# Half-image load and store ring, weight signs moved to the vector engine with PE warm-up matmuls, and a re-ordered vector schedule

A Trainium2 kernel in raw Bass, reviewed for correctness before it was run.

## The reference

~~~python
import numpy as np
import jax
import jax.numpy as jnp
def _softmax(x, axis=-1):
    return jax.nn.softmax(x, axis=axis)
def _gelu(x):
    return jax.nn.gelu(x, approximate=True)
def _silu(x):
    return jax.nn.silu(x)
def _sigmoid(x):
    return jax.nn.sigmoid(x)
def _layernorm(x, axis=-1, eps=1e-05):
    m = jnp.mean(x, axis=axis, keepdims=True)
    v = jnp.var(x, axis=axis, keepdims=True)
    return (x - m) / jnp.sqrt(v + eps)
def _scatter_add(tgt, idx, src, axis=0):
    return tgt.at[idx].add(src)
def _segment_sum(src, seg, n):
    return jax.ops.segment_sum(src, seg, n)
kernel_name = 'mk_conv_preact_d1_conv_nchw256_r4_00f009'
def setup_inputs(seed: int=0):
    np.random.seed(seed)
    _w = jnp.asarray
    def _rec_inputs():
        import jax
        import jax.numpy as jnp
        _gk = jax.random.key(seed)
        x = -0.0002091 + 1 * jax.random.normal(jax.random.fold_in(_gk, 1), (32, 64, 56, 56), jnp.float32)
        return x
    x = _rec_inputs()
    def _L0_conv_setup():
        import jax, jax.numpy as jnp
        import numpy as np
        BOUND = 1.0
        key = jax.random.key(seed)
        kx, kw = jax.random.split(key)
        x = jax.random.normal(kx, (32, 64, 56, 56), dtype=jnp.float32)
        fan_in = 64 * 3 * 3
        fan_out = 64 * 3 * 3
        std = 2.0 * np.sqrt(2.0 / (fan_in + fan_out))
        W = jax.random.normal(kw, (64, 64, 3, 3), dtype=jnp.float32) * std
        return {'x': x, 'W': W}
    _L0_conv_all = _L0_conv_setup()
    _L0_conv_in = {k: v for k, v in _L0_conv_all.items() if k in ('W',)}
    del _L0_conv_all
    return {'x': x, 'L0_conv_W': _L0_conv_in['W']}
def reference(x, L0_conv_W):
    import jax
    import jax.numpy as jnp
    def _L0_conv_ref(x, W):
        import jax, jax.numpy as jnp
        import numpy as np
        BOUND = 1.0
        cw = jnp.clip(W, -BOUND, BOUND)
        bw = cw + jax.lax.stop_gradient(jnp.sign(W) - cw)
        out = jax.lax.conv_general_dilated(x, bw, window_strides=(1, 1), padding=((1, 1), (1, 1)), dimension_numbers=('NCHW', 'OIHW', 'NCHW'))
        return out
    def _gn(v, G=32, eps=1e-05):
        B_, C_, H_, W_ = v.shape
        g = v.reshape(B_, G, C_ // G, H_, W_)
        m = jnp.mean(g, axis=(2, 3, 4), keepdims=True)
        s = jnp.var(g, axis=(2, 3, 4), keepdims=True)
        return ((g - m) / jnp.sqrt(s + eps)).reshape(v.shape)
    def _ln_c(v, eps=1e-06):
        m = jnp.mean(v, axis=1, keepdims=True)
        s = jnp.var(v, axis=1, keepdims=True)
        return (v - m) / jnp.sqrt(s + eps)
    def _ln_t(v, eps=1e-05):
        m = jnp.mean(v, axis=-1, keepdims=True)
        s = jnp.var(v, axis=-1, keepdims=True)
        return (v - m) / jnp.sqrt(s + eps)
    def _to_tokens(v):
        B_, C_, H_, W_ = v.shape
        return v.reshape(B_, C_, H_ * W_).transpose(0, 2, 1)
    def _from_tokens(t, like):
        B_, C_, H_, W_ = like.shape
        return t.transpose(0, 2, 1).reshape(B_, C_, H_, W_)
    x = x + _L0_conv_ref(_gn(x), L0_conv_W)
    return x
_drawn_inputs = setup_inputs
def setup_inputs(seed=0):
    import zlib
    import numpy as np
    out = dict(_drawn_inputs(seed))
    spreads = {}
    factors = {}
    for name, (base, spread) in spreads.items():
        noise = np.random.default_rng([zlib.crc32(name.encode()), seed]).standard_normal(out[name].shape)
        drawn = base * np.exp(spread * noise) if base else spread * noise
        out[name] = jnp.asarray(drawn.astype(out[name].dtype))
    for name, factor in factors.items():
        out[name] = (out[name] * factor).astype(out[name].dtype)
    return out
~~~

## The kernel before

This version passed the check below.

~~~python
from contextlib import ExitStack
import concourse.bass as bass
from concourse import mybir
F32 = mybir.dt.float32
F16 = mybir.dt.float16
ALU = mybir.AluOpType
ACT = mybir.ActivationFunctionType
GROUPS = 32
EPS = 1e-5
SCALE = 2.0 ** 9
XRING = 4
TRING = 2
NRING = 2
def conv_preact_kernel(nc: bass.Bass, x: bass.AP, w: bass.AP, out: bass.AP):
    B, C, H, W = x.shape
    CO, _, KH, KW = w.shape
    assert 2 * C == 128 and CO == C and C // GROUPS == 2 and KH == KW == 3
    assert (C // GROUPS) * H * W * SCALE ** 2 < 65504.0 ** 2
    PAIRS = B // 2
    HW = H * W
    LEAD = 2
    PW = LEAD + W
    PHW = (H + 1) * PW
    BR = 8
    BN = BR * W
    NB = H // BR
    TAPS = KH * KW
    GR = [range(0, 2), range(2, 4), range(4, 6), range(6, 7)]
    NG = len(GR)
    assert BN <= 512 and H % BR == 0 and GR[-1][-1] == NB - 1
    assert PAIRS % XRING == 0 and PAIRS > XRING and XRING % TRING == 0 and TRING == NRING
    FIRST = [(0, 9), (9, 25), (25, 41), (41, 56)]
    REST = [(0, 28), (28, 56)]
    NF, NR = len(FIRST), len(REST)
    PIECE = 14
    def chunks(first):
        return FIRST if first else REST
    def chunks_done(pair, c):
        return (pair - 1) * NR + NF + c + 1
    def chunk_of_row(row, first):
        return next(c for c, (a, b) in enumerate(chunks(first)) if a <= row < b)
    x_pairs = x.rearrange("(n b) c h w -> n (b c) (h w)", b=2)
    out_pairs = out.rearrange("(n b) c h w -> n (b c) (h w)", b=2)
    with ExitStack() as ctx:
        def sb(name, shape, dt):
            return ctx.enter_context(nc.sbuf_tensor(name, shape, dt))
        def sem(name):
            return ctx.enter_context(nc.semaphore(name))
        xbuf = sb("xbuf", [128, XRING, HW], F32)
        xnorm = sb("xnorm", [128, NRING, HW], F32)
        halves = sb("halves", [128, TRING, 2, PHW], F16)
        w_raw = sb("w_raw", [CO, C * TAPS], F32)
        w_pos = sb("w_pos", [CO, C * TAPS], F32)
        w_neg = sb("w_neg", [CO, C * TAPS], F32)
        w_sign = sb("w_sign", [CO, TAPS, 2, C], F16)
        w_taps = sb("w_taps", [128, TAPS, CO], F16)
        ident = sb("ident", [CO, CO], F16)
        stats = sb("stats", [128, NB, 6], F32)
        own = sb("own", [128, 2], F32)
        other = sb("other", [128, 2], F32)
        half_mean, neg_mean, apart, within, square, var, std, inv, ratio, factor = [
            sb(name, [128, 1], F32) for name in
            ("half_mean", "neg_mean", "apart", "within", "square", "var", "std", "inv", "ratio", "factor")]
        coef = sb("coef", [128, XRING, 2], F32)
        zero = sb("zero", [128, 1], F32)
        warm = sb("warm", [128, 1], F32)
        psum = ctx.enter_context(nc.psum_tensor("psum", [128, 8, 512], F32))
        x0_loaded = [sem(f"x0_loaded{g}") for g in range(NG)]
        loaded = [sem(f"loaded{s}") for s in range(XRING)]
        stored = [sem(f"stored{s}") for s in range(XRING)]
        w_loaded = sem("w_loaded")
        w_step = sem("w_step")
        ident_step = sem("ident_step")
        zero_ready = sem("zero_ready")
        borders_ready = sem("borders_ready")
        w_turned = sem("w_turned")
        w_ready = sem("w_ready")
        blocks_ready = sem("blocks_ready")
        coef_step = sem("coef_step")
        var_ready = sem("var_ready")
        std_ready = sem("std_ready")
        coef_ready = sem("coef_ready")
        xnorm_ready = sem("xnorm_ready")
        hi_ready = sem("hi_ready")
        hi_a_ready = sem("hi_a_ready")
        lo_a_ready = sem("lo_a_ready")
        lo_b_ready = sem("lo_b_ready")
        conv_done = sem("conv_done")
        evacuated = sem("evacuated")
        def rows(t, a, b):
            return t[:, a * W:b * W].rearrange("p (h w) -> p h w", w=W)
        def inner(img, slot, lanes, a, b):
            v = halves[lanes, slot, img, :].rearrange("p (h w) -> p h w", w=PW)
            return v[:, a:b, LEAD:LEAD + W]
        LOW, HIGH, ALL = slice(0, 64), slice(64, 128), slice(0, 128)
        def loads_done(it, s):
            return 16 * (it + 1) if s else 16 * it
        block = ctx.enter_context(nc.Block())
        @block.sync
        def _(sp):
            for g, blocks in enumerate(GR):
                part = slice(blocks[0] * BN, (blocks[-1] + 1) * BN)
                sp.dma_start(xbuf[:, 0, part], x_pairs[0][:, part]).then_inc(x0_loaded[g], 16)
            for s in range(1, XRING):
                sp.dma_start(xbuf[:, s, :], x_pairs[s]).then_inc(loaded[s], 16)
            def store(it, s, parts):
                for groups in parts:
                    sp.wait_ge(evacuated, (it * XRING + s) * NG + groups[-1] + 1)
                    part = slice(GR[groups[0]][0] * BN, (GR[groups[-1]][-1] + 1) * BN)
                    sp.dma_start(out_pairs[it * XRING + s][:, part],
                                 xbuf[:, s, part]).then_inc(stored[s], 16)
            with sp.Fori(0, PAIRS // XRING - 1) as it:
                for s in range(XRING):
                    store(it, s, [range(0, 2), range(2, NG)])
                    sp.wait_ge(stored[s], (it + 1) * 32)
                    sp.dma_start(xbuf[:, s, :], x_pairs[(it + 1) * XRING + s]).then_inc(loaded[s], 16)
            last = PAIRS // XRING - 1
            for s in range(XRING):
                store(last, s, [range(g, g + 1) for g in range(NG)] if s == XRING - 1
                      else [range(0, 2), range(2, NG)])
            for s in range(XRING):
                n = NG if s == XRING - 1 else 2
                sp.wait_ge(stored[s], last * 32 + n * 16)
        @block.gpsimd
        def _(pool):
            nc.gpsimd.memset(ident[:], 0.0).then_inc(ident_step, 1)
            pool.wait_ge(ident_step, 1)
            nc.gpsimd.affine_select(out=ident[:], in_=ident[:], compare_op=ALU.not_equal, fill=1.0,
                                    base=0, pattern=[[-1, CO]], channel_multiplier=1).then_inc(ident_step, 1)
            fronts = halves[:].rearrange("p t i (h w) -> p (t i) h w", w=PW)[:, :, :, 0:LEAD]
            nc.gpsimd.memset(fronts, 0.0).then_inc(borders_ready, 1)
            pool.wait_ge(w_loaded, 16)
            nc.gpsimd.tensor_scalar(w_pos[:], w_raw[:], 0.0, None, ALU.is_gt).then_inc(w_step, 1)
            nc.gpsimd.tensor_scalar(w_neg[:], w_raw[:], 0.0, None, ALU.is_lt).then_inc(w_step, 1)
            pool.wait_ge(w_step, 2)
            for j in range(2):
                nc.gpsimd.tensor_tensor(w_sign[:, :, j, :],
                                        w_pos[:].rearrange("o (c t) -> o t c", t=TAPS),
                                        w_neg[:].rearrange("o (c t) -> o t c", t=TAPS),
                                        ALU.subtract).then_inc(w_step, 1)
            def lo_a(pair, slot, first):
                for c, (a, b) in enumerate(chunks(first)):
                    pool.wait_ge(hi_ready, c + 1 if first else chunks_done(pair, c))
                    piece = b - a if first else PIECE
                    for r in range(a, b, piece):
                        nc.gpsimd.tensor_tensor(inner(0, slot, LOW, r, r + piece),
                                                rows(xnorm[LOW, slot, :], r, r + piece),
                                                inner(1, slot, LOW, r, r + piece),
                                                ALU.subtract).then_inc(lo_a_ready, 1)
            lo_a(0, 0, True)
            lo_a(1, 1, False)
            with pool.Fori(1, PAIRS // TRING) as it:
                for s in range(TRING):
                    lo_a(it * TRING + s, s, False)
        PIECES = H // PIECE
        assert PIECES == NF and all(b % PIECE == 0 for _, b in REST)
        def pieces_done(pair, c, first):
            return c + 1 if first else pair * PIECES + REST[c][1] // PIECE
        @block.scalar
        def _(act):
            act.dma_start(w_raw[:], w.rearrange("o c h w -> o (c h w)")).then_inc(w_loaded, 16)
            def deviation(pair, s):
                act.wait_ge(var_ready, pair + 1)
                nc.scalar.activation(std[:], var[:], ACT.Sqrt,
                                     bias=zero[:]).then_inc(std_ready, 1)
            def normalise(pair, s, slot, a, b):
                nc.scalar.activation(xnorm[:, slot, a * W:b * W], xbuf[:, s, a * W:b * W], ACT.Identity,
                                     bias=coef[:, s, 1:2], scale=coef[:, s, 0:1]).then_inc(xnorm_ready, 1)
            def hi(slot, a, b):
                nc.scalar.copy(inner(1, slot, ALL, a, b),
                               rows(xnorm[:, slot, :], a, b)).then_inc(hi_ready, 1)
            def hi_a(slot, a, b):
                nc.scalar.copy(inner(0, slot, HIGH, a, b),
                               rows(xnorm[LOW, slot, :], a, b)).then_inc(hi_a_ready, 1)
            act.wait_ge(zero_ready, 1)
            nc.scalar.activation(warm[:], zero[:], ACT.Sqrt, bias=zero[:])
            act.wait_ge(w_turned, 1)
            nc.scalar.copy(w_taps[:, 0:8, :], psum[:, 0, :].rearrange("p (t o) -> p t o", o=CO)).then_inc(w_ready, 1)
            nc.scalar.copy(w_taps[:, 8, :], psum[:, 1, 0:CO]).then_inc(w_ready, 1)
            deviation(0, 0)
            act.wait_ge(coef_ready, 2)
            for c, (a, b) in enumerate(FIRST):
                normalise(0, 0, 0, a, b)
                act.wait_ge(xnorm_ready, c + 1)
                hi(0, a, b)
                hi_a(0, a, b)
            def pair_after(pair, s, slot, free):
                deviation(pair, s)
                act.wait_ge(coef_ready, 2 * (pair + 1))
                if free:
                    act.wait_ge(lo_b_ready, chunks_done(pair - NRING, NR - 1))
                for a, b in REST:
                    normalise(pair, s, slot, a, b)
                if free:
                    act.wait_ge(conv_done, (pair - TRING + 1) * NB)
                for c, (a, b) in enumerate(REST):
                    act.wait_ge(xnorm_ready, chunks_done(pair, c))
                    hi(slot, a, b)
                    hi_a(slot, a, b)
            deviation(1, 1)
            act.wait_ge(coef_ready, 4)
            for c, (a, b) in enumerate(REST):
                normalise(1, 1, 1, a, b)
                act.wait_ge(xnorm_ready, chunks_done(1, c))
                hi(1, a, b)
                hi_a(1, a, b)
            act.wait_ge(lo_b_ready, NF)
            pair_after(2, 2, 0, True)
            pair_after(3, 3, 1, True)
            with act.Fori(1, PAIRS // XRING) as it:
                for s in range(XRING):
                    pair_after(it * XRING + s, s, s % TRING, True)
        @block.vector
        def _(dve):
            nc.vector.memset(zero[:], 0.0).then_inc(zero_ready, 1)
            def block_stats(s, blocks):
                for n in blocks:
                    nc.vector.bn_stats(stats[:, n, :], xbuf[:, s, n * BN:(n + 1) * BN]).then_inc(blocks_ready, 1)
            STEPS = 10
            def wait_blocks(pair):
                dve.wait_ge(blocks_ready, (pair + 1) * NB)
            def aggregate():
                nc.vector.bn_aggr(own[:], stats[:]).then_inc(coef_step, 1)
            def swap(pair):
                dve.wait_ge(coef_step, pair * STEPS + 1)
                nc.vector.tensor_scalar(half_mean[:], own[:, 0:1], -0.5, None, ALU.mult).then_inc(coef_step, 1)
                nc.vector.stream_shuffle(other[:], own[:], [i ^ 1 for i in range(32)]).then_inc(coef_step, 1)
            def combine(pair):
                dve.wait_ge(coef_step, pair * STEPS + 3)
                nc.vector.tensor_scalar(apart[:], own[:, 0:1], other[:, 0:1], 0.5 / SCALE,
                                        ALU.subtract, ALU.mult).then_inc(coef_step, 1)
                nc.vector.tensor_scalar(within[:], own[:, 1:2], other[:, 1:2], 0.5 / SCALE ** 2,
                                        ALU.add, ALU.mult).then_inc(coef_step, 1)
                nc.vector.tensor_scalar(neg_mean[:], other[:, 0:1], -0.5, half_mean[:],
                                        ALU.mult, ALU.add).then_inc(coef_step, 1)
            def between(pair):
                dve.wait_ge(coef_step, pair * STEPS + 6)
                nc.vector.tensor_scalar(square[:], apart[:], apart[:], EPS / SCALE ** 2,
                                        ALU.mult, ALU.add).then_inc(coef_step, 1)
            def variance(pair):
                dve.wait_ge(coef_step, pair * STEPS + 7)
                nc.vector.tensor_tensor(var[:], within[:], square[:], ALU.add).then_inc(var_ready, 1)
            def inverse(pair):
                dve.wait_ge(std_ready, pair + 1)
                nc.vector.reciprocal(inv[:], std[:]).then_inc(coef_step, 1)
            def newton_a(pair):
                dve.wait_ge(coef_step, pair * STEPS + 8)
                nc.vector.tensor_scalar(ratio[:], var[:], inv[:], inv[:], ALU.mult, ALU.mult).then_inc(coef_step, 1)
            def newton_b(pair):
                dve.wait_ge(coef_step, pair * STEPS + 9)
                nc.vector.tensor_scalar(factor[:], ratio[:], -0.5, 1.5, ALU.mult, ALU.add).then_inc(coef_step, 1)
            def scale_and_bias(pair, s):
                dve.wait_ge(coef_step, pair * STEPS + 10)
                nc.vector.tensor_scalar(coef[:, s, 0:1], factor[:], inv[:], None, ALU.mult).then_inc(coef_ready, 1)
                nc.vector.tensor_scalar(coef[:, s, 1:2], factor[:], inv[:], neg_mean[:],
                                        ALU.mult, ALU.mult).then_inc(coef_ready, 1)
            def lo_b(pair, slot, c, first=False):
                a, b = chunks(first)[c]
                dve.wait_ge(hi_ready, c + 1 if first else chunks_done(pair, c))
                dve.wait_ge(lo_a_ready, pieces_done(pair, c, first))
                nc.vector.tensor_tensor(inner(1, slot, LOW, a, b), rows(xnorm[HIGH, slot, :], a, b),
                                        inner(1, slot, HIGH, a, b), ALU.subtract).then_inc(lo_b_ready, 1)
            def evacuate(pair, s, g):
                b0, n = GR[g][0], len(GR[g])
                dve.wait_ge(conv_done, pair * NB + b0 + n)
                x_part = xbuf[:, s, b0 * BN:(b0 + n) * BN].rearrange("p (n m) -> p n m", m=BN)
                nc.vector.scalar_tensor_tensor(x_part, psum[:, b0:b0 + n, 0:BN], 1.0 / SCALE, x_part,
                                               ALU.mult, ALU.add).then_inc(evacuated, 1)
            for g, blocks in enumerate(GR):
                dve.wait_ge(x0_loaded[g], 16)
                block_stats(0, blocks)
            wait_blocks(0)
            aggregate()
            swap(0)
            combine(0)
            between(0)
            variance(0)
            inverse(0)
            newton_a(0)
            newton_b(0)
            scale_and_bias(0, 0)
            dve.wait_ge(loaded[1], loads_done(0, 1))
            block_stats(1, range(0, 3))
            lo_b(0, 0, 0, True)
            block_stats(1, range(3, NB))
            wait_blocks(1)
            aggregate()
            swap(1)
            combine(1)
            between(1)
            variance(1)
            lo_b(0, 0, 1, True)
            inverse(1)
            dve.wait_ge(loaded[2], loads_done(0, 2))
            block_stats(2, range(0, 1))
            newton_a(1)
            lo_b(0, 0, 2, True)
            newton_b(1)
            block_stats(2, range(1, 2))
            scale_and_bias(1, 1)
            block_stats(2, range(2, 3))
            lo_b(0, 0, 3, True)
            def pair_step(it, s, more, most, ahead):
                pair = it * XRING + s
                slot2, slot3 = (s + 2) % XRING, (s + 3) % XRING
                if most:
                    block_stats(slot2, range(3, NB))
                    wait_blocks(pair + 2)
                evacuate(pair, s, 0)
                if most:
                    aggregate()
                if more:
                    lo_b(pair + 1, (s + 1) % TRING, 0)
                if most:
                    swap(pair + 2)
                evacuate(pair, s, 1)
                if most:
                    combine(pair + 2)
                if more:
                    lo_b(pair + 1, (s + 1) % TRING, 1)
                if most:
                    between(pair + 2)
                if ahead:
                    dve.wait_ge(loaded[slot3], loads_done(it + (s + 3) // XRING, slot3))
                    block_stats(slot3, range(0, 1))
                if most:
                    variance(pair + 2)
                evacuate(pair, s, 2)
                if most:
                    inverse(pair + 2)
                if ahead:
                    block_stats(slot3, range(1, 2))
                if most:
                    newton_a(pair + 2)
                if ahead:
                    block_stats(slot3, range(2, 3))
                if most:
                    newton_b(pair + 2)
                evacuate(pair, s, 3)
                if most:
                    scale_and_bias(pair + 2, slot2)
            with dve.Fori(0, PAIRS // XRING - 1) as it:
                for s in range(XRING):
                    pair_step(it, s, True, True, True)
            for s in range(XRING):
                pair_step(PAIRS // XRING - 1, s, s + 1 < XRING, s + 2 < XRING, s + 3 < XRING)
        @block.tensor
        def _(pe):
            pe.wait_ge(ident_step, 2)
            pe.wait_ge(w_step, 4)
            for t in range(TAPS):
                mm = pe.matmul(psum[:, t // 8, (t % 8) * CO:(t % 8 + 1) * CO],
                               w_sign[:, t, :, :].rearrange("o j c -> o (j c)"), ident[:],
                               start=True, stop=True)
            mm.then_inc(w_turned, 1)
            ORDER = sorted(range(TAPS), key=lambda t: abs(t // KW - 1))
            def convolve(pair, slot, first=False, banks_used=True):
                for n in range(NB):
                    last_row = min((n + 1) * BR, H - 1)
                    c = chunk_of_row(last_row, first)
                    if n == 0 or c != chunk_of_row(min(n * BR, H - 1), first):
                        done = c + 1 if first else chunks_done(pair, c)
                        pe.wait_ge(hi_a_ready, done)
                        pe.wait_ge(lo_a_ready, pieces_done(pair, c, first))
                        pe.wait_ge(lo_b_ready, done)
                    if banks_used and n in [g[0] for g in GR]:
                        g = [g[0] for g in GR].index(n)
                        pe.wait_ge(evacuated, (pair - 1) * NG + g + 1)
                    for k, t in enumerate(ORDER):
                        dy, dx = t // KW - 1, t % KW - 1
                        a, b = max(n * BR, -dy), min((n + 1) * BR, H - dy)
                        for img, cols in enumerate((LOW, HIGH)):
                            at = (a + dy) * PW + LEAD + dx
                            v = halves[:, slot, img, at:at + (b - a) * PW].rearrange("p (h w) -> p h w", w=PW)
                            mm = pe.matmul(psum[cols, n, (a - n * BR) * W:(b - n * BR) * W], w_taps[:, t, :],
                                           v[:, :, 0:W],
                                           start=(k == 0), stop=(k == TAPS - 1))
                    mm.then_inc(conv_done, 1)
            pe.wait_ge(w_ready, 2)
            pe.wait_ge(borders_ready, 1)
            convolve(0, 0, first=True, banks_used=False)
            convolve(1, 1)
            with pe.Fori(1, PAIRS // TRING) as it:
                for s in range(TRING):
                    convolve(it * TRING + s, s)
_INS = ["x", "L0_conv_W"]
def kernel(**inputs):
    import numpy as _np
    import concourse.bacc as _bacc
    from concourse import mybir as _mybir
    from concourse.bass_utils import run_bass_kernel_spmd as _run
    nc = _bacc.Bacc("TRN2", target_bir_lowering=False, num_devices=1)
    arrays, args = {}, []
    for name in _INS:
        a = _np.ascontiguousarray(inputs[name])
        arrays[f"in_{name}_dram"] = a
        args.append(nc.dram_tensor(f"in_{name}_dram", a.shape, _mybir.dt.from_np(a.dtype), kind="ExternalInput").ap())
    shape = tuple(inputs["x"].shape)
    args.append(nc.dram_tensor("out_0_dram", shape, _mybir.dt.float32, kind="ExternalOutput").ap())
    conv_preact_kernel(nc, *args)
    r = _run(nc, [arrays], core_ids=[0])
    return r.results[0]["out_0_dram"]
~~~

## The change

The change refills each `xbuf` slot in two halves, so the next image pair starts loading as soon as half of the old one is stored. The weight sign is computed on the vector engine in two instructions instead of on GpSimd, and ten dummy matmuls warm the PE clock before the convolution. The vector program now runs the statistics one pair further ahead, using `bn_stats` blocks to fill the gaps in the coefficient chain and between evacuations.

~~~diff
--- before.py
+++ after.py
@@ -10,8 +10,9 @@
 SCALE = 2.0 ** 9
 XRING = 4
 TRING = 2
 NRING = 2
+WARM_UP = 10
 def conv_preact_kernel(nc: bass.Bass, x: bass.AP, w: bass.AP, out: bass.AP):
     B, C, H, W = x.shape
     CO, _, KH, KW = w.shape
     assert 2 * C == 128 and CO == C and C // GROUPS == 2 and KH == KW == 3
@@ -26,8 +27,12 @@
     NB = H // BR
     TAPS = KH * KW
     GR = [range(0, 2), range(2, 4), range(4, 6), range(6, 7)]
     NG = len(GR)
+    PARTS = [range(0, 2), range(2, NG)]
+    NP = len(PARTS)
+    def part_of(groups):
+        return slice(GR[groups[0]][0] * BN, (GR[groups[-1]][-1] + 1) * BN)
     assert BN <= 512 and H % BR == 0 and GR[-1][-1] == NB - 1
     assert PAIRS % XRING == 0 and PAIRS > XRING and XRING % TRING == 0 and TRING == NRING
     FIRST = [(0, 9), (9, 25), (25, 41), (41, 56)]
     REST = [(0, 28), (28, 56)]
@@ -50,10 +55,9 @@
         xnorm = sb("xnorm", [128, NRING, HW], F32)
         halves = sb("halves", [128, TRING, 2, PHW], F16)
         w_raw = sb("w_raw", [CO, C * TAPS], F32)
         w_pos = sb("w_pos", [CO, C * TAPS], F32)
-        w_neg = sb("w_neg", [CO, C * TAPS], F32)
-        w_sign = sb("w_sign", [CO, TAPS, 2, C], F16)
+        w_sign = sb("w_sign", [CO, TAPS, C], F16)
         w_taps = sb("w_taps", [128, TAPS, CO], F16)
         ident = sb("ident", [CO, CO], F16)
         stats = sb("stats", [128, NB, 6], F32)
         own = sb("own", [128, 2], F32)
@@ -65,10 +69,11 @@
         zero = sb("zero", [128, 1], F32)
         warm = sb("warm", [128, 1], F32)
         psum = ctx.enter_context(nc.psum_tensor("psum", [128, 8, 512], F32))
         x0_loaded = [sem(f"x0_loaded{g}") for g in range(NG)]
-        loaded = [sem(f"loaded{s}") for s in range(XRING)]
-        stored = [sem(f"stored{s}") for s in range(XRING)]
+        loaded = [[sem(f"loaded{s}_{h}") for h in range(NP)] for s in range(XRING)]
+        stored = [[sem(f"stored{s}_{h}") for h in range(NP)] for s in range(XRING)]
+        last_stored = sem("last_stored")
         w_loaded = sem("w_loaded")
         w_step = sem("w_step")
         ident_step = sem("ident_step")
         zero_ready = sem("zero_ready")
@@ -97,48 +102,39 @@
             return 16 * (it + 1) if s else 16 * it
         block = ctx.enter_context(nc.Block())
         @block.sync
         def _(sp):
-            for g, blocks in enumerate(GR):
-                part = slice(blocks[0] * BN, (blocks[-1] + 1) * BN)
+            for g in range(NG):
+                part = part_of([g])
                 sp.dma_start(xbuf[:, 0, part], x_pairs[0][:, part]).then_inc(x0_loaded[g], 16)
             for s in range(1, XRING):
-                sp.dma_start(xbuf[:, s, :], x_pairs[s]).then_inc(loaded[s], 16)
-            def store(it, s, parts):
-                for groups in parts:
-                    sp.wait_ge(evacuated, (it * XRING + s) * NG + groups[-1] + 1)
-                    part = slice(GR[groups[0]][0] * BN, (GR[groups[-1]][-1] + 1) * BN)
-                    sp.dma_start(out_pairs[it * XRING + s][:, part],
-                                 xbuf[:, s, part]).then_inc(stored[s], 16)
+                for h, groups in enumerate(PARTS):
+                    part = part_of(groups)
+                    sp.dma_start(xbuf[:, s, part], x_pairs[s][:, part]).then_inc(loaded[s][h], 16)
+            def store(pair, s, groups, done):
+                sp.wait_ge(evacuated, pair * NG + groups[-1] + 1)
+                part = part_of(groups)
+                sp.dma_start(out_pairs[pair][:, part], xbuf[:, s, part]).then_inc(done, 16)
             with sp.Fori(0, PAIRS // XRING - 1) as it:
                 for s in range(XRING):
-                    store(it, s, [range(0, 2), range(2, NG)])
-                    sp.wait_ge(stored[s], (it + 1) * 32)
-                    sp.dma_start(xbuf[:, s, :], x_pairs[(it + 1) * XRING + s]).then_inc(loaded[s], 16)
-            last = PAIRS // XRING - 1
+                    pair = it * XRING + s
+                    for h, groups in enumerate(PARTS):
+                        store(pair, s, groups, stored[s][h])
+                        sp.wait_ge(stored[s][h], (it + 1) * 16)
+                        part = part_of(groups)
+                        sp.dma_start(xbuf[:, s, part], x_pairs[pair + XRING][:, part]).then_inc(loaded[s][h], 16)
             for s in range(XRING):
-                store(last, s, [range(g, g + 1) for g in range(NG)] if s == XRING - 1
-                      else [range(0, 2), range(2, NG)])
-            for s in range(XRING):
-                n = NG if s == XRING - 1 else 2
-                sp.wait_ge(stored[s], last * 32 + n * 16)
+                for groups in PARTS if s < XRING - 1 else [range(g, g + 1) for g in range(NG)]:
+                    store(PAIRS - XRING + s, s, groups, last_stored)
+            sp.wait_ge(last_stored, 16 * ((XRING - 1) * NP + NG))
         @block.gpsimd
         def _(pool):
             nc.gpsimd.memset(ident[:], 0.0).then_inc(ident_step, 1)
             pool.wait_ge(ident_step, 1)
             nc.gpsimd.affine_select(out=ident[:], in_=ident[:], compare_op=ALU.not_equal, fill=1.0,
                                     base=0, pattern=[[-1, CO]], channel_multiplier=1).then_inc(ident_step, 1)
             fronts = halves[:].rearrange("p t i (h w) -> p (t i) h w", w=PW)[:, :, :, 0:LEAD]
             nc.gpsimd.memset(fronts, 0.0).then_inc(borders_ready, 1)
-            pool.wait_ge(w_loaded, 16)
-            nc.gpsimd.tensor_scalar(w_pos[:], w_raw[:], 0.0, None, ALU.is_gt).then_inc(w_step, 1)
-            nc.gpsimd.tensor_scalar(w_neg[:], w_raw[:], 0.0, None, ALU.is_lt).then_inc(w_step, 1)
-            pool.wait_ge(w_step, 2)
-            for j in range(2):
-                nc.gpsimd.tensor_tensor(w_sign[:, :, j, :],
-                                        w_pos[:].rearrange("o (c t) -> o t c", t=TAPS),
-                                        w_neg[:].rearrange("o (c t) -> o t c", t=TAPS),
-                                        ALU.subtract).then_inc(w_step, 1)
             def lo_a(pair, slot, first):
                 for c, (a, b) in enumerate(chunks(first)):
                     pool.wait_ge(hi_ready, c + 1 if first else chunks_done(pair, c))
                     piece = b - a if first else PIECE
@@ -212,8 +208,14 @@
                     pair_after(it * XRING + s, s, s % TRING, True)
         @block.vector
         def _(dve):
             nc.vector.memset(zero[:], 0.0).then_inc(zero_ready, 1)
+            dve.wait_ge(w_loaded, 16)
+            nc.vector.tensor_scalar(w_pos[:], w_raw[:], 0.0, -1.0, ALU.is_gt, ALU.add).then_inc(w_step, 1)
+            dve.wait_ge(w_step, 1)
+            nc.vector.scalar_tensor_tensor(w_sign[:], w_raw[:].rearrange("o (c t) -> o t c", t=TAPS), 0.0,
+                                           w_pos[:].rearrange("o (c t) -> o t c", t=TAPS),
+                                           ALU.is_ge, ALU.add).then_inc(w_step, 1)
             def block_stats(s, blocks):
                 for n in blocks:
                     nc.vector.bn_stats(stats[:, n, :], xbuf[:, s, n * BN:(n + 1) * BN]).then_inc(blocks_ready, 1)
             STEPS = 10
@@ -278,82 +280,90 @@
             inverse(0)
             newton_a(0)
             newton_b(0)
             scale_and_bias(0, 0)
-            dve.wait_ge(loaded[1], loads_done(0, 1))
-            block_stats(1, range(0, 3))
+            def part_loaded(it, s, h):
+                dve.wait_ge(loaded[s][h], loads_done(it, s))
+            def stats_of(it, s, blocks):
+                for n in blocks:
+                    for h, groups in enumerate(PARTS):
+                        if n == GR[groups[0]][0]:
+                            part_loaded(it, s, h)
+                    block_stats(s, [n])
+            stats_of(0, 1, range(0, 3))
             lo_b(0, 0, 0, True)
-            block_stats(1, range(3, NB))
+            stats_of(0, 1, range(3, NB))
             wait_blocks(1)
             aggregate()
             swap(1)
             combine(1)
             between(1)
             variance(1)
             lo_b(0, 0, 1, True)
             inverse(1)
-            dve.wait_ge(loaded[2], loads_done(0, 2))
-            block_stats(2, range(0, 1))
+            stats_of(0, 2, range(0, 1))
             newton_a(1)
             lo_b(0, 0, 2, True)
             newton_b(1)
-            block_stats(2, range(1, 2))
+            stats_of(0, 2, range(1, 2))
             scale_and_bias(1, 1)
-            block_stats(2, range(2, 3))
+            stats_of(0, 2, range(2, 5))
             lo_b(0, 0, 3, True)
-            def pair_step(it, s, more, most, ahead):
+            stats_of(0, 2, range(5, NB))
+            wait_blocks(2)
+            def pair_step(it, s, lo, coefs, blocks):
                 pair = it * XRING + s
-                slot2, slot3 = (s + 2) % XRING, (s + 3) % XRING
-                if most:
-                    block_stats(slot2, range(3, NB))
-                    wait_blocks(pair + 2)
+                slot1, slot2, slot3 = (s + 1) % TRING, (s + 2) % XRING, (s + 3) % XRING
+                turn3 = it + (s + 3) // XRING
+                def after_next(step, *args):
+                    if coefs:
+                        step(*args)
+                def third(n):
+                    if blocks:
+                        stats_of(turn3, slot3, [n])
+                after_next(aggregate)
+                third(0)
+                after_next(swap, pair + 2)
+                third(1)
+                after_next(combine, pair + 2)
                 evacuate(pair, s, 0)
-                if most:
-                    aggregate()
-                if more:
-                    lo_b(pair + 1, (s + 1) % TRING, 0)
-                if most:
-                    swap(pair + 2)
+                after_next(between, pair + 2)
+                third(2)
+                after_next(variance, pair + 2)
+                if lo:
+                    lo_b(pair + 1, slot1, 0)
+                after_next(inverse, pair + 2)
                 evacuate(pair, s, 1)
-                if most:
-                    combine(pair + 2)
-                if more:
-                    lo_b(pair + 1, (s + 1) % TRING, 1)
-                if most:
-                    between(pair + 2)
-                if ahead:
-                    dve.wait_ge(loaded[slot3], loads_done(it + (s + 3) // XRING, slot3))
-                    block_stats(slot3, range(0, 1))
-                if most:
-                    variance(pair + 2)
+                after_next(newton_a, pair + 2)
+                third(3)
+                after_next(newton_b, pair + 2)
+                third(4)
+                after_next(scale_and_bias, pair + 2, slot2)
+                if lo:
+                    lo_b(pair + 1, slot1, 1)
                 evacuate(pair, s, 2)
-                if most:
-                    inverse(pair + 2)
-                if ahead:
-                    block_stats(slot3, range(1, 2))
-                if most:
-                    newton_a(pair + 2)
-                if ahead:
-                    block_stats(slot3, range(2, 3))
-                if most:
-                    newton_b(pair + 2)
+                third(5)
+                third(6)
+                if blocks:
+                    wait_blocks(pair + 3)
                 evacuate(pair, s, 3)
-                if most:
-                    scale_and_bias(pair + 2, slot2)
             with dve.Fori(0, PAIRS // XRING - 1) as it:
                 for s in range(XRING):
                     pair_step(it, s, True, True, True)
             for s in range(XRING):
                 pair_step(PAIRS // XRING - 1, s, s + 1 < XRING, s + 2 < XRING, s + 3 < XRING)
         @block.tensor
         def _(pe):
             pe.wait_ge(ident_step, 2)
-            pe.wait_ge(w_step, 4)
+            pe.wait_ge(w_step, 2)
             for t in range(TAPS):
-                mm = pe.matmul(psum[:, t // 8, (t % 8) * CO:(t % 8 + 1) * CO],
-                               w_sign[:, t, :, :].rearrange("o j c -> o (j c)"), ident[:],
-                               start=True, stop=True)
+                for lanes in (LOW, HIGH):
+                    mm = pe.matmul(psum[lanes, t // 8, (t % 8) * CO:(t % 8 + 1) * CO],
+                                   w_sign[:, t, :], ident[:], start=True, stop=True)
             mm.then_inc(w_turned, 1)
+            for _ in range(WARM_UP):
+                pe.matmul(psum[LOW, 7, :], w_sign[:, 0, :], w_sign[:].rearrange("o t c -> o (t c)")[:, 0:512],
+                          start=True, stop=True)
             ORDER = sorted(range(TAPS), key=lambda t: abs(t // KW - 1))
             def convolve(pair, slot, first=False, banks_used=True):
                 for n in range(NB):
                     last_row = min((n + 1) * BR, H - 1)
~~~

## The check

The check is the build for the chip, then a run in the instruction-level simulator with its race detector on. The run must end, and the outputs must be finite and agree with the reference within bounds. The ways it can end:

A. it passes
B. a data race: two accesses to the same memory (SBUF, PSUM or DRAM) that nothing orders, a PSUM bank conflict among them
C. a semaphore race: a wait that different increments can meet, or an increment or clear that is not ordered with a wait and can change what the wait sees
D. deadlock or hang: instructions wait on each other for ever, whether the build finds the cycle, the simulator stops, or the run times out
E. NaN or inf turns up in an output or on the way
F. wrong values: finite, but they differ from the reference by more than the check allows
G. a read of memory that was never written or still holds another tile's data, or an access out of bounds
H. the build refuses the kernel: no space, an operand or instruction that the hardware rules do not allow, or a check of the builder such as low-precision accumulation
I. the chip stops the program with an error

## The review, before the run

**`xbuf` halves.** `part_of` gives columns 0:1792 (rows 0–31) and 1792:3136.
- The refill of half 0 follows `sp.wait_ge(evacuated, pair * NG + 2)` and then `stored[s][h]`.
- Group 1 is evacuated after conv block 3. That block's last row is 32, so PE has waited for chunk 1 of `hi_a_ready`, and both ACT `normalise` reads are finished.
- For pair 0, block 3 needs FIRST chunk 2 (rows 25–40), which also covers rows 0–31.
- Evacuations 2 and 3 touch only half 1. The pair's `bn_stats` reads were waited for by `wait_blocks`. Safe.

**DMA counts.** `stored[s][h]` gains 16 per trip and is waited at `(it + 1) * 16`, with one DMA in flight.
- `loaded[s][h]` for slots 1–3 is 16 from the start plus 3×16. The last wait is `loads_done(3, 3)` = 64.
- Slot 0 gets 16 per trip; step s=1 waits for `16*(it+1)`.
- `last_stored` receives 3·2+4 = 10 stores and is waited only at 160, the total.

**Vector counts.** The prologue now ends at 21 blocks, matching `wait_blocks(2)`.
- Step p adds seven blocks for p+3 and waits for `(p+4)*7`.
- `coef_step` still gains ten per pair in the same order.
- In the tail, blocks run only for pair 15, coefficients for 14 and 15, and `lo_b` for 13–15. All agree.

**Deadlock.** `third(0)` in step p needs the load of p+3, which follows the stores of p−1, evacuated in the previous step.
- `inverse(p+2)` needs ACT to finish pair p+1. That needs `coef_ready` for p+1, `lo_b` of p−1 and the convolution of p−1, all earlier.
- `evacuate(p, 1)` needs `lo_b(p, 1)`, issued in step p−1. No cycle.

**`xnorm` and `halves`.** `scale_and_bias(p+2)` moved ahead of evacuations 2 and 3. It still follows evacuation 1, so for p ≥ 1 `hi_a` of both chunks of p is complete before ACT overwrites that `xnorm` slot. `hi` still waits for the whole convolution of p.

**Weights.** `(w>0) − 1 + (w>=0)` gives 1, 0 or −1. The read of `w_pos` has `dve.wait_ge(w_step, 1)`, and PE waits for 2. The two 64-row matmuls into LOW and HIGH give the same `[c, o]` copies as the old 128-column operand. The LOW/HIGH output form was already used in `convolve`.

**Warm-up.** The operand is 512 of 576 columns and the output is 64×512 fp32, one bank. Bank 7 is used by no convolution block and never read. The ten overwrites are all from PE in order, while ACT reads banks 0 and 1.

**`neg_mean`.** `combine(p+2)` overwrites what `scale_and_bias(p+1)` read. The old order had an ACT chain between them through `lo_b`. Now the order rests on DVE waiting for later DVE instructions (`wait_blocks`, and `swap`'s wait on `aggregate`). With in-order completion this is closed.

**Least trust: `stats`.** There is one buffer of seven blocks. `after_next(aggregate)` issues `bn_aggr(own[:], stats[:])`, and the next call, `third(0)`, issues `bn_stats(stats[:, 0, :], ...)`. Between them stands only `part_loaded`, a DMA wait; the wait on `aggregate` comes afterwards, in `swap`. The old order put the first such write after that wait.

This is a write after a read on one engine with no semaphore. The Trainium skill's "VectorE: DVE Perf Modes" page reports stale same-engine reads after writes, not the reverse. "TensorE: Matmul & The Clock Gate" calls the VectorE queue strict FIFO. The earlier reader should therefore consume `stats` before the 448-element `bn_stats` writes its result. A detector that demands completion for every same-engine pair would report it; one that treats reads and later writes of an in-order engine as ordered would not. No line of code closes this.

**Numerics and build.** The arithmetic on the data path is unchanged. About 42 semaphores are used, and SBUF use falls.

Chances: A 0.56, B 0.34, C 0.02, D 0.02, E 0.01, F 0.01, G 0.01, H 0.02, I 0.01.
Forecast: A

## The result

The version failed with a data race.

~~~text
RaceCondition: Single-core race (core 0)
WRITE(stats) without proper synchronization with prior op READ(stats) which is DVE instruction #55, but this WRITE is only synchronized with DVE instructions through #54.
Prior Instruction I-569 : DVE BNStatsAggregate out=[dt.float32@own_set:[[2, 128], [1, 2]]] in=[dt.float32@stats_set:[[42, 128], [1, 42]]]  update:S[coef_step]++1
Current Instruction I-575 : DVE BNStats wait:S[loaded3_0]>=R[DVE_tmp_572] out=[dt.float32@stats_set:[[42, 128], [1, 6]]] in=[dt.float32@xbuf_set+9408:[[12544, 128], [1, 448]]]  update:S[blocks_ready]++1
~~~

## The repair

A later version passed the same check. Against the failing version:

~~~diff
--- before.py
+++ after.py
@@ -59,7 +59,7 @@
         w_sign = sb("w_sign", [CO, TAPS, C], F16)
         w_taps = sb("w_taps", [128, TAPS, CO], F16)
         ident = sb("ident", [CO, CO], F16)
-        stats = sb("stats", [128, NB, 6], F32)
+        stats = sb("stats", [128, 2, NB, 6], F32)
         own = sb("own", [128, 2], F32)
         other = sb("other", [128, 2], F32)
         half_mean, neg_mean, apart, within, square, var, std, inv, ratio, factor = [
@@ -217,12 +217,12 @@
                                            ALU.is_ge, ALU.add).then_inc(w_step, 1)
             def block_stats(s, blocks):
                 for n in blocks:
-                    nc.vector.bn_stats(stats[:, n, :], xbuf[:, s, n * BN:(n + 1) * BN]).then_inc(blocks_ready, 1)
+                    nc.vector.bn_stats(stats[:, s % 2, n, :], xbuf[:, s, n * BN:(n + 1) * BN]).then_inc(blocks_ready, 1)
             STEPS = 10
             def wait_blocks(pair):
                 dve.wait_ge(blocks_ready, (pair + 1) * NB)
-            def aggregate():
-                nc.vector.bn_aggr(own[:], stats[:]).then_inc(coef_step, 1)
+            def aggregate(s):
+                nc.vector.bn_aggr(own[:], stats[:, s % 2]).then_inc(coef_step, 1)
             def swap(pair):
                 dve.wait_ge(coef_step, pair * STEPS + 1)
                 nc.vector.tensor_scalar(half_mean[:], own[:, 0:1], -0.5, None, ALU.mult).then_inc(coef_step, 1)
@@ -272,7 +272,7 @@
                 dve.wait_ge(x0_loaded[g], 16)
                 block_stats(0, blocks)
             wait_blocks(0)
-            aggregate()
+            aggregate(0)
             swap(0)
             combine(0)
             between(0)
@@ -293,7 +293,7 @@
             lo_b(0, 0, 0, True)
             stats_of(0, 1, range(3, NB))
             wait_blocks(1)
-            aggregate()
+            aggregate(1)
             swap(1)
             combine(1)
             between(1)
@@ -320,7 +320,7 @@
                 def third(n):
                     if blocks:
                         stats_of(turn3, slot3, [n])
-                after_next(aggregate)
+                after_next(aggregate, slot2)
                 third(0)
                 after_next(swap, pair + 2)
                 third(1)
~~~

## Which parts matter

Each of these was run through the same check:

- only the part of the repair at lines 62 to 62 (from `stats = sb("stats", [128, NB, 6], F32)`) of the failing version: was refused by the build ("AssertionError: bn_stats output free size must be 6, got 42 /   line 410, in kernel: conv_preact_kernel(nc, *args) /   line 209, in conv_preact_kernel: @block.vector")
- only the part of the repair at lines 220 to 220 (from `nc.vector.bn_stats(stats[:, n, :], xbuf[:, s, n * BN:(n + 1) * BN]).th`) of the failing version: was refused by the build ("IndexError: too many indices for AP: access pattern is 3-dimensional, but 4 were indexed /   line 410, in kernel: conv_preact_kernel(nc, *args) /   line 209, in conv_preact_kernel: @block.vector")
- the repair without its part at lines 62 to 62 (from `stats = sb("stats", [128, NB, 6], F32)`) of the failing version: was refused by the build ("IndexError: too many indices for AP: access pattern is 3-dimensional, but 4 were indexed /   line 410, in kernel: conv_preact_kernel(nc, *args) /   line 209, in conv_preact_kernel: @block.vector")
- the repair without its part at lines 220 to 220 (from `nc.vector.bn_stats(stats[:, n, :], xbuf[:, s, n * BN:(n + 1) * BN]).th`) of the failing version: was refused by the build ("AssertionError: bn_stats output free size must be 6, got 42 /   line 410, in kernel: conv_preact_kernel(nc, *args) /   line 209, in conv_preact_kernel: @block.vector")

## Why

**The fault.** In the loop, `pair_step` begins its work with these two lines:

- `after_next(aggregate)` issues `nc.vector.bn_aggr(own[:], stats[:])`, which reads all seven blocks of `stats`.
- `third(0)` goes through `stats_of` to `nc.vector.bn_stats(stats[:, n, :], ...)` with n = 0, which writes the first six columns of the same buffer.

The only wait between them is the one in `part_loaded`, on `loaded[s][h]`. That semaphore is raised by loads, so it says nothing about `bn_aggr`. The wait that does cover `bn_aggr` is `dve.wait_ge(coef_step, pair * STEPS + 1)`, the first line of `swap`. It stands after `third(0)`.

**The message in numbers.** Count the vector instructions that do work, from one.

- The start-up and weights take 3, and pair 0's seven `bn_stats` reach 10.
- Pair 0's coefficient chain, from `aggregate` to `scale_and_bias`, takes 13 more and reaches 23.
- Pair 1's blocks with the first `lo_b` reach 31, and its `aggregate`, `swap`, `combine`, `between` and `variance` reach 39.
- The interleaved rest of the prologue ends with pair 2's blocks 5 and 6, at #53 and #54.

`wait_blocks(2)` waits for 21 blocks, so DVE is synchronised through #54. The first step of the first trip then issues `bn_aggr` as #55 and `third(0)` as #56. The message has these values: the read is #55, and the write is "only synchronized with DVE instructions through #54". Its input `xbuf_set+9408` is slot 3 (3 × 3136), which is `slot3` for s = 0. Its only wait is `loaded3_0`.

The load cannot supply the order indirectly. In this step it is the initial load. In later steps it depends on the evacuation of pair p−1, which comes before `aggregate` for p+2.

The old schedule issued the first block of pair p+3 after `between`, hence after `swap`'s wait. The new prologue also keeps `stats_of(0, 2, range(0, 1))` after `swap(1)`.

**The repair.** `stats` becomes `[128, 2, NB, 6]`. `block_stats` writes half `s % 2`, and `aggregate(s)` reads half `s % 2`. Slots follow pairs modulo 4, so slot parity is pair parity. `bn_aggr` for p+2 and `bn_stats` for p+3 now touch different bytes.

The half read for p+2 is next written for p+4, one step later. By then `swap(p+2)` has waited for that `bn_aggr`. This cures the hazard: the conflicting bytes are gone, and the order on reuse comes from a real wait.

**The parts.** The allocation alone, or the repair without the new `bn_stats` index, was refused with "bn_stats output free size must be 6, got 42". The index alone, or the repair without the allocation, was refused for indexing a 3-dimensional pattern four ways. These runs show only that the two lines need each other. None reached the race detector. The `aggregate(s)` definition and its call sites were not tried apart.

**Unrelated.** The half-slot loads and stores, `last_stored`, the weight signs, the warm-up matmuls and the moved `scale_and_bias` are untouched by the repair, and that version passed.

**Smaller alternative, not run.** Issue `third(0)` after `after_next(swap, pair + 2)`, so that `swap`'s wait precedes the write.

**Not settled.** Only one report is printed. The same two lines recur in every step with `coefs` and `blocks` both true, but no report for them is shown.

## On a chip

Nothing shown settles whether this does harm on a chip: the Trainium skill's "VectorE: DVE Perf Modes" page says a Vector instruction that is not held can start before the earlier one has finished, but its measured stale data are reads after writes, not a write overtaking a read. Here the earlier reader takes 42 elements and the later writer must stream 448 inputs, so damage looks unlikely, but that is inference from the code's shapes.

## The review in hindsight

The review named the cause exactly: the single `stats` buffer, `aggregate` followed by `third(0)`, only a DMA wait between them, and the old order that had put the write behind `swap`'s wait. It then chose A at 0.56 over B at 0.34.

The step that went wrong is to let the forecast rest on "The earlier reader should therefore consume `stats` before the 448-element `bn_stats` writes its result." That argues from issue order and likely timing. The check asks whether a semaphore orders the two accesses. A FIFO queue fixes the order of issue; it does not say that one instruction has completed before the next starts, and the Vector engine page the review cited says a same-engine successor that is not held can start early. The review went on to write "No line of code closes this", which by its own account left the suspicion open, and still forecast a pass.

The code offered evidence on how to weigh it. The passing version kept a completed wait on `bn_aggr` before the next `bn_stats`, and so does the new prologue. The review itself closed another same-engine write after read by completion, when it argued that `hi_a` is complete before ACT overwrites `xnorm`. Counting instructions to the loop head would have given the gap directly: synchronised through #54, reader at #55, writer next.

Its other findings, on DMA counts, block counts, bank 7 and `neg_mean`, fit the later version, which passed with nothing changed but the `stats` allocation and indexing.

## What to carry to other kernels

When a schedule is re-ordered to fill gaps, list for each single-buffered scratch tile its last reader and its next writer, and find the wait that covers the reader's completion between them, even when both run on one engine. For a reader that is an engine instruction, a wait on a load does not count unless that load was itself held back until the reader had completed, and a wait that the old order passed through may now come after the write. If work for the next item must start before that wait, give the scratch tile a second half indexed by the item's parity, change the allocation, the writer and the reader together, and make the same check for the next writer of each half.
